# A change to a kernel

A Trainium2 kernel in raw Bass. Each change is traced through the code before it is run; then its result is given, and at the end why.

## The inputs

From the reference program:

~~~python
kernel_name = 'mk_adj_preln_d2_adj_r2_505a44'
~~~

The reference program's inputs, by name, type and shape:

~~~text
x: float32 [4096, 256]
adj: float32 [4096, 4096]
L0_gnn_weight: float32 [256, 256]
L0_gnn_bias: float32 [256]
L0_gnn_node_w: float32 [256, 1]
L0_gnn_edge_w: float32 [256, 256]
L1_gnn_W: float32 [256, 256]
~~~

## The kernel

This version passes the check below. Parts that the changes do not touch are left out, as marked.

~~~python
import math
from contextlib import ExitStack
import concourse.bass as bass
from concourse import mybir
P = 128
ALU = mybir.AluOpType
ACT = mybir.ActivationFunctionType
F32 = mybir.dt.float32
BF16 = mybir.dt.bfloat16
F16 = mybir.dt.float16
I32 = mybir.dt.int32
AX = mybir.AxisListType.X
RMAX = bass.bass_isa.ReduceOp.max
RADD = bass.bass_isa.ReduceOp.add
# ... lines 15 to 20 left out
GB = 4
# ... lines 22 to 27 left out
def gnn_program(nc, x, adj, weight, bias, node_w, edge_w, W1, out):
    N, D = x.shape
    NB = N // P
    NG = NB // GB
# ... lines 32 to 35 left out
    CH = 512
    NCH = N // CH
# ... lines 38 to 41 left out
    UNITS = 2
    HALVES = 4
    UW = N // UNITS
    GT = GB * TILES
    EW = TILES * P
    EXP = 127 + 8
    MASK = -(1 << 23)
    TPC = CH // P
    table_h = nc.dram_tensor("table_h", [N, D], F32, kind="Internal").ap()
    table_y = nc.dram_tensor("table_y", [N, DYP], F32, kind="Internal").ap()
    rows = lambda t: t.rearrange("(b p) d -> p b d", p=P)
    x_r, out_r, th_r, ty_r = rows(x), rows(out), rows(table_h), rows(table_y)
    with ExitStack() as ctx:
        def sb(name, shape, dt=F32):
            return ctx.enter_context(nc.sbuf_tensor(name, shape, dt))
        def sem(name):
            return ctx.enter_context(nc.semaphore(name))
        bank = [ctx.enter_context(nc.psum_tensor(f"bank{i}", [P, CH], F32)) for i in range(8)]
# ... lines 60 to 69 left out
        logit = sb("logit", [P, NB])
        natt = sb("natt", [P, NB])
        alpha = sb("alpha", [P, NB])
        col = sb("col", [P, 24, NB])
        cs = lambda k: col[:, k, :]
        front = sb("front", [P, 3, 2 * GB * D])
        hs = front[:, 1, :].rearrange("p (k b d) -> p k b d", k=2, b=GB)
# ... lines 77 to 85 left out
        def arena(off, *shape, dt=F32):
            n = 1
            for s in shape:
                n *= s
            words = n if dt == F32 else (n + 1) // 2
            v = work[:, off:off + words]
            if dt != F32:
                v = v.bitcast(dt)
            if len(shape) == 2:
                v = v.rearrange("p (a b) -> p a b", a=shape[0])
            if len(shape) == 3:
                v = v.rearrange("p (a b c) -> p a b c", a=shape[0], b=shape[1])
            return v, off + words
# ... lines 99 to 123 left out
        grp = lambda g: bass.ds(g * GB, GB) if not isinstance(g, int) else slice(g * GB, g * GB + GB)
# ... lines 125 to 151 left out
        f0 = Front("f0")
        f0.x_in = [sem(f"f0_x_in{g}") for g in range(NG)]
# ... lines 154 to 161 left out
        def front_scale(d, f, g):
            d.wait_ge(f.sqrt, g + 1)
            d.reciprocal(rstd[:, :], std[:, :])
# ... lines 165 to 167 left out
        def front_std(a, f, g):
            a.wait_ge(f.var, g + 1)
            a.activation(std[:, :], mv[:, :, 1], ACT.Sqrt, bias=eps_t[:, 0:1])
            a.drain().then_inc(f.sqrt, 1)
        def front_norm(a, f, src, g, k):
            a.wait_ge(f.rstd, g + 1)
            a.wait_ge(f.t, GB * (g + 1))
            for b in range(GB):
                a.activation(hs[:, k, b, :], src[:, b, :], ACT.Relu, bias=nmr[:, b:b + 1],
                             scale=rstd[:, b:b + 1]).then_inc(f.h, 1)
        def front_transpose(t, f, g, k):
            t.wait_ge(f.hT, g + 1)
            for b in range(GB):
                t.wait_ge(f.h, GB * g + b + 1)
                for c in range(KD):
                    last = t.transpose(bank[b // 2][:, ((b % 2) * KD + c) * P:((b % 2) * KD + c + 1) * P],
                                       hs[:, k, b, c * P:(c + 1) * P], ident[:, :])
# ... lines 185 to 201 left out
        S1, S2 = cs(0), cs(1)
        MEAN, VAR, STD, RSTD, NMR = (cs(k) for k in range(15, 20))
# ... lines 204 to 213 left out
        def norm_scale(d, f, i):
            d.wait_ge(f.sqrt, i + 1)
            d.reciprocal(RSTD[:, span(i)], STD[:, span(i)])
# ... lines 217 to 219 left out
        def norm_root(a, f, i):
            a.wait_ge(f.var, i + 1)
            a.activation(STD[:, span(i)], VAR[:, span(i)], ACT.Sqrt, bias=eps_t[:, 0:1])
            a.drain().then_inc(f.sqrt, 1)
            a.wait_ge(f.rstd, i + 1)
        def norm_rows(a, f, g):
            for n in range(g * GB, g * GB + GB):
                a.activation(hsA[:, n, :], x1[:, n, :], ACT.Relu, bias=NMR[:, n:n + 1],
# ... lines 228 to 245 left out
        def norm_squares(d, B, g):
            d.wait_ge(B.front.h, GB * (g + 1))
            for b in range(GB):
                n = g * GB + b
                d.tensor_tensor_reduce(out=fs[:, b, :], in0=hsA[:, n, :], in1=hsA[:, n, :], scale=1.0, scalar=0.0,
                                       op0=ALU.mult, op1=ALU.add, accum_out=S1[:, n:n + 1])
# ... lines 252 to 261 left out
        s_ewTc = sem("s_ewTc")
        s_eet = sem("s_eet")
        s_hi = sem("s_hi")
        s_rest = sem("s_rest")
        s_mid = sem("s_mid")
        s_restfree = sem("s_restfree")
        s_th = [sem("s_th0"), sem("s_th1")]
        s_red = sem("s_red")
        s_all = sem("s_all")
        s_negmax = sem("s_negmax")
# ... lines 272 to 277 stand in the diff
        ad, o = arena(o, N)
        pt, o = arena(o, 2, CH)
        stg, o = arena(o, D)
        gT, o = arena(o, KD, P)
        xr, o = arena(o, D)
        ag, o = arena(o, D)
        agT, o = arena(o, KD, P)
        sc, o = arena(o, 8)
        assert o <= WORK, o
        A = {n: sem("ga_" + n) for n in (
            "hn", "staged", "stage_free", "setT", "setTc", "adj", "x", "done", "gT", "gTc", "scores",
            "masked", "max", "exp", "weights", "pt", "ptc", "agg", "aggc", "aggT", "aggTc", "proj")}
        def ga_sp(e):
            e.dma_start(hn, th_r).then_inc(A["hn"], 16)
# ... lines 292 to 296 left out
        def ga_dve(d):
# ... lines 298 to 304 left out
            with d.Fori(0, NB) as i:
# ... lines 306 to 308 left out
                for c in range(NCH):
                    d.wait_ge(A["scores"], NCH * i + c + 1)
                    d.tensor_tensor(em[:, c * CH:(c + 1) * CH], em[:, c * CH:(c + 1) * CH],
# ... lines 312 to 320 left out
                d.reciprocal(sc[:, 3:4], sc[:, 2:3])
# ... lines 322 to 324 left out
                d.tensor_tensor(sc[:, 4:5], sc[:, 3:4], natt[:, bass.ds(i, 1)], ALU.mult)
# ... lines 326 to 329 left out
        def ga_pe(t):
# ... lines 331 to 339 left out
            with t.Fori(0, NB) as i:
# ... lines 341 to 346 left out
                for c in range(NCH):
                    t.wait_ge(A["masked"], NCH * i + c + 1)
                    for k in range(KD):
                        last = t.matmul(bank[c % 2][:, :], gT[:, k, :], hnT[:, k, c * CH:(c + 1) * CH],
# ... lines 351 to 377 left out
        def ga_act(a):
# ... lines 379 to 384 left out
            with a.Fori(0, NB) as i:
# ... lines 386 to 388 left out
                a.activation(em, em, ACT.Exp, bias=sc[:, 1:2], accum_out=sc[:, 2:3]).then_inc(A["exp"], 1)
# ... lines 390 to 396 left out
        adu, o = arena(0, 2, UNITS, UW)
        abf, o = arena(o, HALVES, UW, dt=BF16)
# ... lines 399 to 404 left out
        iow, o = arena(o, EW, dt=F16)
# ... lines 406 to 420 left out
        cnt, o = arena(o, 2, GB, UNITS)
        ends, o = arena(o, 2, GB)
        vt, o = arena(o, GB, 2 * SLOTS + 2, dt=F16)
        oh, o = arena(o, 2 * GT, SLOTS)
        oh = oh.rearrange("p (k n) s -> p k n s", k=2)
        rr, o = arena(o, GT)
        jj, o = arena(o, GT)
        ixf, o = arena(o, 2, GT)
        ee, o = arena(o, 2, GT)
        es, o = arena(o, GB, SLOTS)
        sm, o = arena(o, 6, GB)
        pr, o = arena(o, GB, SLOTS)
        e3, o = arena(o, GT, 4, dt=BF16)
        m3, o = arena(o, GB, 4, dt=BF16)
# ... lines 435 to 440 stand in the diff
        am = flat[:, 2 * GB * D:2 * GB * D + GB * EW].bitcast(BF16).rearrange("p (k b e) -> p k b e", k=2, b=GB)
        spare = flat[:, 2 * GB * D + GB * EW:]
        assert KEY == D
        key = fs[:, 0:2, :]
        aT = spare[:, 2 * KEY:2 * KEY + 2 * D].rearrange("p (k c n) -> p k c n", k=2, c=KD)
        low = spare[:, 2 * KEY + 2 * D:].bitcast(BF16)
        oe = low[:, 0:GT * 3 * SLOTS].rearrange("p (n q s) -> p n q s", q=3, s=SLOTS)
        zeros = low[:, GT * 3 * SLOTS:GT * 3 * SLOTS + GB * SLOTS]
# ... lines 449 to 455 stand in the diff
        last_e = sb("last_e", [P, NB])
        bad = sb("bad", [P, NB])
        badc = sb("badc", [P, 2])
# ... lines 459 to 464 stand in the diff
            "pack",
            "key",
            "nv",
            "start",
# ... lines 469 to 475 stand in the diff
            "exp_g",
            "dot",
            "ohe",
            "es",
            "smax",
            "m3",
            "pexp",
            "mx",
            "den",
            "less",
            "otp",
            "otp_act",
            "agg",
            "aggc",
            "proj",
# ... lines 491 to 496 stand in the diff
            p.iota(iok, pattern=[[1, KEY]], base=0, channel_multiplier=0, allow_small_or_imprecise_dtypes=True)
            p.drain()
            p.iota(posc, pattern=[[P, TILES]], base=0, channel_multiplier=1, allow_small_or_imprecise_dtypes=True)
            p.memset(wid, 0.0)
# ... lines 501 to 506 stand in the diff
                p.affine_select(out=wid[:, m, :], in_=wid[:, m, :], compare_op=ALU.not_equal, fill=float(KEY << m),
                                base=0, pattern=[[-1, P]], channel_multiplier=1)
            p.affine_select(out=upper, in_=upper, compare_op=ALU.is_gt, fill=0.0, base=0, pattern=[[1, P]],
                            channel_multiplier=-1)
            p.drain().then_inc(s_const, 1)
        def load_block(e, n, k):
            if isinstance(n, int) and n < 2:
                rows_n = adj[n * P:(n + 1) * P, :]
            else:
                e.wait_ge(L["conv"], UNITS * (n - 1))
# ... lines 517 to 522 stand in the diff
                    load_block(e, 2 * j + EARLY + n, n)
        def unit_conv(a, g, k, u):
            b, h = u // UNITS, u % UNITS
            a.wait_ge(L["adj"][b % 2], 16 * (2 * g + b // 2 + 1))
            a.wait_ge(L["pack"], UNITS * GB * g + UNITS * b + h + 1)
            a.activation(abf[:, u % HALVES, :], adu[:, b % 2, h, :], ACT.Copy,
# ... lines 529 to 539 stand in the diff
            def body(wd, ls, at_, ag_):
                def conv(u, group):
                    if group:
                        g, k = group
                        if u == 0 and not (isinstance(g, int) and g < 2):
                            a.wait_ge(L["nv"], g - 1)
                        unit_conv(a, g, k, u)
                ahead = (wd[0] + 1, 1 - wd[1]) if wd and not (isinstance(wd[0], int) and wd[0] + 1 >= NG) else None
                def ott(b):
                    if at_:
                        g, k = at_
                        if b == 0:
                            a.wait_ge(L["otp"], g + 1)
                        a.wait_ge(L["ott"], GB * g + b + 1)
                        a.activation(ot[:, b * TILES:(b + 1) * TILES, :],
                                     t6b[:, 0:EW].rearrange("p (q n) -> p q n", q=TILES),
                                     ACT.Copy).then_inc(L["otc"], 1)
                def aggregate(b):
                    if ag_:
                        g, k = ag_
                        a.wait_ge(L["agg"], GB * g + b + 2 * GB + 1)
# ... lines 561 to 570 stand in the diff
                for b in (0, 1):
                    ott(2 * b)
                    ott(2 * b + 1)
                    if n == NG + 2:
                        norm_rows(a, bf.front, 4 + b)
                    aggregate(b)
                if n == NG + 1:
                    norm_root(a, bf.front, 0)
                    for done in BATCHES[0]:
                        norm_rows(a, bf.front, done)
# ... lines 581 to 588 stand in the diff
                    g, k = at_
                    a.wait_ge(L["smax"], g + 1)
                    for b in range(GB):
# ... lines 592 to 599 stand in the diff
                    a.wait_ge(L["agg"], GB * g + 2 * GB)
                    a.wait_ge(L["pexp"], g + 1)
                    for n in range(BY_DVE, GT):
                        last = a.activation(otp[:, n, :], ot[:, n, :], ACT.Copy, scale=pe_[:, n:n + 1])
                    last.then_inc(L["otp_act"], 1)
            staged(a, body, 1)
        def fast_pool(p):
            def body(wd, ls, at_, ag_):
                if ls:
                    g, k = ls
                    p.wait_ge(L["agg"], GB * g + 2)
                    p.wait_ge(L["idx"], g + 1)
                    p.sem_inc(s_go, 1)
                    for n in range(GT):
                        if n == GT // 2:
                            p.wait_ge(L["agg"], GB * g + GB)
                            p.sem_inc(s_go, 1)
                            if isinstance(g, int) and g == NG - 1:
                                spill_totals(p)
                        p.indirect_dma_start(gat[:, k, n, :], None, table_h,
# ... lines 620 to 627 stand in the diff
            staged(p, body, 1)
        ix = ixf.bitcast(I32)
        def fast_flag(p):
            p.wait_ge(L["flag1"], 1)
            p.partition_all_reduce(badc[:, 1:2], badc[:, 0:1], P, RMAX)
            p.drain()
            p.tensor_copy(flag[:, :], badc[:, 1:2])
            p.drain().then_inc(s_flag, 1)
        def general_path(eng, *parts):
            eng.wait_ge(s_flag, 1)
# ... lines 638 to 648 left out
        def unit_pack(t, g, u, banks):
            b, h = u // UNITS, u % UNITS
            into = bank[banks[b % 2]]
            if h == 0:
                t.wait_ge(L["key"], GB * g + b + 1)
                t.matmul(into[:, 0:KEY], idb, iokb, start=True, stop=False)
            t.wait_ge(L["conv"], UNITS * GB * g + UNITS * b + h + 1)
            for m in range(BITS // UNITS):
                mm = h * BITS // UNITS + m
                last = t.matmul(into[:, 0:KEY], wid[:, mm, :], abf[:, u % HALVES, m * KEY:(m + 1) * KEY],
                                start=False, stop=(mm == BITS - 1))
            last.then_inc(L["pack"], 1)
        def early_pe(t):
# ... lines 662 to 669 stand in the diff
            t.sem_inc(L["proj"], 2)
            def body(wd, ls, at_, ag_):
                def pack(u):
                    if wd:
                        unit_pack(t, wd[0], u, (0, 1))
                def proj(b):
                    if not ag_:
                        return
                    g, k = ag_
                    t.wait_ge(L["aggc"], GB * g + b + 1)
# ... lines 680 to 687 left out
                def ott(b):
                    if at_:
                        g, k = at_
                        if b == 0 and not ag_:
# ... lines 692 to 695 left out
                        for q in range(TILES):
                            last = t.transpose(t6b[:, q * P:(q + 1) * P], am[:, k, b, q * P:(q + 1) * P], idb)
                        last.then_inc(L["ott"], 1)
                def aggregate(b, c):
                    if ag_:
                        g, k = ag_
# ... lines 702 to 716 left out
                if ls:
                    t.wait_ge(L["nv"], ls[0] + 1)
                    t.matmul(bank[2][:, 0:GB], upper, nvb, start=True, stop=True).then_inc(L["start"], 1)
                if ag_ and not (isinstance(ag_[0], int) and ag_[0] == 0):
                    t.wait_ge(L["aggc"], GB * ag_[0])
# ... lines 722 to 728 left out
                if ls:
                    g, k = ls
                    for b in range(GB):
                        t.wait_ge(L["m"], GB * g + b + 1)
                        for q in range(TILES):
                            last = t.matmul(bank[2 + b // 2][:, ((b % 2) * TILES + q) * 33:
                                                             ((b % 2) * TILES + q) * 33 + 33],
                                            am[:, k, b, q * P:(q + 1) * P], vt[:, b, 0:33], start=True, stop=True)
# ... lines 737 to 745 left out
                if at_ and ag_:
                    t.wait_ge(L["aggc"], GB * ag_[0] + 2)
                def exp_g(first, last_):
                    if at_:
                        g, k = at_
                        for p in range(first, last_):
                            if p >= 3:
                                t.wait_ge(L["dot"], GT // 2 * g + p - 2)
                            elif p == 0 and ls:
                                t.wait_ge(L["idx"], ls[0] + 1)
                            for n in (2 * p, 2 * p + 1):
                                b, q = n // TILES, n % TILES
                                for c in range(3):
                                    last = t.matmul(bank[EB[p % 3]][:, n % 2 * D:(n % 2 + 1) * D],
                                                    am[:, k, b, q * P:(q + 1) * P],
                                                    gx_b[:, at(g * GB + b), c * D:(c + 1) * D],
                                                    start=(c == 0), stop=(c == 2))
                            last.then_inc(L["exp_g"], 1)
                exp_g(0, GT // 4)
                pack(2)
                pack(3)
                exp_g(GT // 4, GT // 4 + 2)
                pack(4)
                pack(5)
                exp_g(GT // 4 + 2, GT // 2)
                pack(6)
# ... lines 772 to 777 stand in the diff
                    for q in range(TILES):
                        for b in range(GB):
                            n = b * TILES + q
                            for v in range(3):
                                last = t.matmul(bank[2][:, b * SLOTS:(b + 1) * SLOTS], ot[:, n, :], oe[:, n, v, :],
                                                start=False, stop=(q == TILES - 1 and b == GB - 1 and v == 2))
                    last.then_inc(L["es"], 1)
                for b in (2, 3):
                    for c in range(KD):
                        aggregate(b, c)
                proj(2)
                proj(3)
                if at_:
                    t.wait_ge(L["m3"], g + 1)
                    for n in range(GT):
                        last = t.matmul(bank[3][:, n * 4:n * 4 + 3], am[:, k, n // TILES, n % TILES * P:
# ... lines 794 to 799 left out
        def keys(d, g, k, pair, banks):
            bs = (2 * pair, 2 * pair + 1)
            d.wait_ge(L["pack"], UNITS * GB * g + UNITS * (2 * pair + 2) + HALVES)
            d.tensor_copy(ddum[:, :], eps_t[:, :])
            for b in bs:
                d.max(t16[:, k, b, 0:8], bank[banks[b % 2]][:, 0:KEY])
            d.drain()
            for b in bs:
                d.match_replace(key[:, b % 2, :], t16[:, k, b, 0:8], bank[banks[b % 2]][:, 0:KEY], -1.0) \
                    .then_inc(L["key"], 1)
            d.drain()
            for b in bs:
                d.max(t16[:, k, b, 8:16], key[:, b % 2, :])
            d.drain()
        es_sums = bank[2][:, 0:GB * SLOTS].rearrange("p (b s) -> p b s", s=SLOTS)
# ... lines 815 to 829 stand in the diff
                if at_:
                    d.wait_ge(L["es"], at_[0] + 1)
                    d.scalar_tensor_tensor(es, pr, -1e30, es_sums, ALU.mult, ALU.add)
                then(d, d.tensor_copy(ti, t16[:, k, :, :]))
                if at_:
                    d.tensor_reduce(sm[:, 0, :], es, AX, ALU.max)
                then(d, d.tensor_scalar(ti, ti, KEY - 1, None, ALU.bitwise_and))
                if at_:
                    d.tensor_scalar(sm[:, 1, :], sm[:, 0, :], -1.0, None, ALU.mult)
                    d.tensor_copy(m3[:, :, 0], sm[:, 0, :])
                d.tensor_copy(cf, ti)
                if at_:
                    d.drain().then_inc(L["smax"], 1)
                    d.tensor_tensor(sm[:, 4, :], sm[:, 0, :], m3[:, :, 0], ALU.subtract)
                else:
                    d.drain()
                then(d, d.tensor_tensor(wf, t16[:, k, :, :], cf, ALU.subtract))
# ... lines 847 to 849 left out
                if at_:
                    d.tensor_tensor(m3[:, :, 2], sm[:, 4, :], m3[:, :, 1], ALU.subtract)
                    d.drain().then_inc(L["m3"], 1)
                for v in range(BPW):
                    if v + 1 < BPW:
                        d.tensor_tensor(r1, (wf, r1)[v > 0], tp, ALU.subtract)
# ... lines 856 to 867 left out
                d.tensor_scalar(wf, s16, float(KEY), None, ALU.is_ge)
                d.tensor_scalar(tw, s16.bitcast(I32), 23, None, ALU.logical_shift_right)
                d.tensor_reduce(alpha[:, grp(g)], cnt[:, k, :, :], AX, ALU.add)
# ... lines 871 to 875 left out
                d.tensor_tensor(sm[:, 5, :], alpha[:, grp(g)], nv[:, k, :], ALU.not_equal)
                d.tensor_scalar(vt[:, :, 0:SLOTS], tw, EXP, None, ALU.subtract)
                d.tensor_copy(vt[:, :, SLOTS:2 * SLOTS], ti)
                d.drain()
        def fast_dve(d):
            d.memset(zeros, 0.0)
            d.drain()
            d.sem_inc(L["otp"], 1)
            d.sem_inc(L["x1"], 2 * GB)
            bc = lambda v, shape, axis: v.unsqueeze(axis).broadcast_to(shape)
            def edges(g, k):
                d.wait_ge(L["start"], g + 1)
                then(d, d.tensor_copy(ends[:, 0, :], bank[2][:, 0:GB]))
                d.tensor_copy(vt[:, :, 2 * SLOTS:2 * SLOTS + 1].rearrange("p b o -> p (b o)"), ends[:, 0, :])
                d.tensor_copy(first_e[:, grp(g)], ends[:, 0, :])
# ... lines 891 to 902 stand in the diff
                    d.wait_ge(L["v"], 2 * g + v + 1)
                    d.tensor_tensor(rr[:, half].rearrange("p (b q) -> p b q", q=TILES), bc(posc, [P, 2, TILES], 1),
                                    sel[:, :, 32].rearrange("p (b q) -> p b q", q=TILES), ALU.subtract)
                    d.tensor_copy(jt[:, half, :], sel[:, :, SLOTS:2 * SLOTS])
                d.drain()
                for v in range(2):
                    half = slice(v * GT // 2, (v + 1) * GT // 2)
                    sel = bank[2 + v][:, 0:33 * GT // 2].rearrange("p (n s) -> p n s", s=33)
                    d.scalar_tensor_tensor(jt[:, half, :], sel[:, :, 0:SLOTS], float(KEY), jt[:, half, :], ALU.mult,
                                           ALU.add)
                then(d, d.tensor_tensor(oh[:, k, :, :], bc(iok[:, 0:SLOTS], [P, GT, SLOTS], 1),
                                        bc(rr, [P, GT, SLOTS], 2), ALU.is_equal))
# ... lines 915 to 920 left out
            def dots(g, k, first, last):
                for p in range(first, last):
                    for n in (2 * p, 2 * p + 1):
# ... lines 924 to 928 left out
                        dot = d.tensor_tensor_reduce(out=junk[:, n % 4, :], in0=gat[:, k, n, :],
                                                     in1=bank[EB[p % 3]][:, n % 2 * D:(n % 2 + 1) * D],
                                                     scale=1.0, scalar=0.0, op0=ALU.mult, op1=ALU.add,
                                                     accum_out=ee[:, 0, n:n + 1])
                        if n % 2:
                            dot.then_inc(L["dot"], 1)
            def by_slot(g, k):
# ... lines 936 to 938 left out
                d.tensor_tensor(pr, bc(iok[:, 0:SLOTS], [P, GB, SLOTS], 1),
                                bc(nv[:, k, :], [P, GB, SLOTS], 2), ALU.is_ge)
                then(d, d.tensor_tensor(r, e, e3[:, :, 0], ALU.subtract))
                then(d, d.tensor_copy(e3[:, :, 1], r))
                then(d, d.tensor_tensor(e3[:, :, 2], r, e3[:, :, 1], ALU.subtract))
# ... lines 944 to 946 left out
            def row_max(g, k):
# ... lines 948 to 953 left out
                then(d, d.tensor_tensor(sm[:, 4, :], sm[:, 0, :], m3[:, :, 0], ALU.subtract))
                then(d, d.tensor_copy(m3[:, :, 1], sm[:, 4, :]))
                d.tensor_tensor(m3[:, :, 2], sm[:, 4, :], m3[:, :, 1], ALU.subtract)
                d.drain().then_inc(L["m3"], 1)
            def weights(g, k):
                d.wait_ge(L["den"], g + 1)
                d.reciprocal(sm[:, 4, :], sm[:, 2, :])
# ... lines 961 to 963 left out
                d.tensor_tensor(ee[:, 1, :], ee[:, 0, :], ee[:, 1, :], ALU.subtract)
                d.tensor_tensor(sm[:, 3, :], sm[:, 4, :], natt[:, grp(g)], ALU.mult)
                d.drain().then_inc(L["less"], 1)
                d.wait_ge(L["agg"], GB * g + 2 * GB)
                d.wait_ge(L["pexp"], g + 1)
                d.tensor_tensor(otp[:, 0:BY_DVE, :], ot[:, 0:BY_DVE, :],
                                bc(pe_[:, 0:BY_DVE], [P, BY_DVE, P], 2), ALU.mult)
                d.drain().then_inc(L["otp"], 1)
            def new_x(g, k, b):
                d.wait_ge(L["xb"], g + 1)
                d.wait_ge(L["proj"], GB * g + b // 2 * 2 + 4)
                d.scalar_tensor_tensor(x1[:, at(g * GB + b), :],
                                       bank[7 - b // 2][:, b % 2 * D:(b % 2 + 1) * D], sm[:, 3, b:b + 1],
# ... lines 977 to 995 stand in the diff
                if n == NG + 1:
                    spill_places(d)
                if n == NG + 2:
                    norm_columns(d, bf.front, 0)
                    norm_scale(d, bf.front, 1)
                    for done in BATCHES[0]:
                        norm_squares(d, bf, done)
                if ag_:
                    new_x(*ag_, 0)
                    new_x(*ag_, 1)
                if n == NG + 1:
                    norm_scale(d, bf.front, 0)
                if n == NG + 2:
                    norm_squares(d, bf, 4)
                    norm_squares(d, bf, 5)
                if at_:
                    dots(*at_, 0, GT // 4)
                if wd:
                    keys(d, *wd, 0, (0, 1))
                if at_:
                    dots(*at_, GT // 4, GT // 2)
                    by_slot(*at_)
                if wd:
                    keys(d, *wd, 1, (0, 1))
                if wd:
                    edge_list(d, *wd, at_)
                elif at_:
                    row_max(*at_)
                if n == NG:
                    norm_stats(d, 0)
                    norm_stats(d, 1)
                if n == NG + 1:
                    norm_stats(d, 4)
                    norm_stats(d, 5)
# ... lines 1030 to 1035 stand in the diff
                    norm_stats(d, 2)
                    norm_stats(d, 3)
                    d.drain().then_inc(bf.front.var, 1)
                if n == NG + 1:
                    norm_stats(d, 6)
                    d.drain().then_inc(bf.front.var, 1)
            staged(d, body, 1)
            d.drain()
        o = mx_end
        ys, o = arena(o, NB, DYP)
        ys = ys.rearrange("p (g b) d -> p g b d", g=NG)
# ... lines 1047 to 1066 left out
        def then(d, ins):
            d.drain()
# ... lines 1069 to 1071 left out
        def artanh_first(d, i_, y, u, t):
            then(d, d.tensor_scalar(y, i_, CLIP, None, ALU.min))
            then(d, d.tensor_scalar(u, y, -1.0, 1.0, ALU.mult, ALU.add))
            then(d, d.reciprocal(t, u))
            then(d, d.scalar_tensor_tensor(y, y, 2.0, t, ALU.mult, ALU.mult))
            d.tensor_scalar(u, y, 1.0, None, ALU.add)
        def artanh_second(d, o_, y, u, t):
            then(d, d.tensor_scalar(u, u, 1.0, None, ALU.subtract))
            then(d, d.tensor_scalar(t, u, 0.0, None, ALU.is_equal))
            d.tensor_tensor(u, u, t, ALU.add)
            then(d, d.tensor_tensor(o_, o_, t, ALU.add))
            then(d, d.reciprocal(t, u))
            then(d, d.scalar_tensor_tensor(o_, o_, 0.5, t, ALU.mult, ALU.mult))
            then(d, d.tensor_tensor(o_, o_, y, ALU.mult))
        XN, MN, ATH, Z, TH, R, Q, GAM, GR, GM1, T1, T2, T3 = (cs(k) for k in range(2, 15))
        def lengths_dve(d, part):
# ... lines 1088 to 1094 left out
            if part == 2:
                hear(d)
                d.reciprocal(Z, XN)
# ... lines 1098 to 1105 left out
        def mobius_dve(d, c, phase):
# ... lines 1107 to 1110 left out
            if phase == 1:
# ... lines 1112 to 1114 left out
                d.reciprocal(T1, MN)
                then(d, d.tensor_scalar(T2, MN, EPS, None, ALU.is_gt))
                then(d, d.tensor_tensor(T1, T1, T2, ALU.mult))
            if phase == 2:
# ... lines 1119 to 1123 left out
                then(d, d.reciprocal(T1, Q))
                then(d, d.tensor_scalar(GAM, T1, 2.0, 1e-15, ALU.mult, ALU.max))
                d.tensor_tensor(GR, GAM, R, ALU.mult)
                then(d, d.tensor_scalar(GM1, GAM, 1.0, None, ALU.subtract))
# ... lines 1128 to 1135 left out
        at2, o = arena(o, 2, CH)
# ... lines 1137 to 1184 left out
        def squares(d, n):
            v = nom[:, at(n), 0:D]
            d.scalar_tensor_tensor(fs[:, 0, :], v, 0.0, v, ALU.max, ALU.mult, accum_out=SP[:, at(n)])
            d.scalar_tensor_tensor(fs[:, 1, :], v, 0.0, v, ALU.min, ALU.mult, accum_out=SN[:, at(n)])
# ... lines 1189 to 1197 left out
        iow2, o = arena(o, MW, dt=F16)
# ... lines 1199 to 1232 left out
        def spill_counts(d):
            d.tensor_tensor(nva, last_e[:, :], first_e[:, :], ALU.subtract)
            d.drain().then_inc(X["counts"], 1)
        def spill_totals(p):
            p.wait_ge(X["counts"], 1)
            p.partition_all_reduce(total, nva, P, RADD)
            p.drain().then_inc(X["total"], 1)
        def spill_places(d):
# ... lines 1241 to 1243 left out
            then(d, d.tensor_scalar(over, total, float(MW), 0.0, ALU.subtract, ALU.max))
# ... lines 1245 to 1248 left out
            d.tensor_scalar(spill_first, first_e[:, :], float(MW), float(MW), ALU.max, ALU.subtract)
            d.tensor_scalar(spill_last, last_e[:, :], float(MW), float(MW), ALU.max, ALU.subtract)
# ... lines 1251 to 1259 left out
            d.tensor_scalar(place, place, 1.0, None, ALU.subtract)
# ... lines 1261 to 1267 left out
        def spill_moves(v, blocks):
            for n in blocks:
                v.tensor_scalar(move[:, n, :], iow[:, 0:SW], place[:, n:n + 1], None, ALU.is_equal)
# ... lines 1271 to 1312 left out
        def fm_dve(d):
            d.sem_inc(F["m"], 2)
            d.wait_ge(F["const"], 1)
            def mask(n):
                d.wait_ge(F["t"], n + 1)
                d.tensor_scalar(mm1[:, 0:MW], iow2, last_e[:, n:n + 1], None, ALU.is_lt)
                then(d, d.tensor_scalar(mm1[:, MW:CW], iow2[:, 0:SW], spill_last[:, n:n + 1], None, ALU.is_lt))
                d.scalar_tensor_tensor(mm2[:, n % 2, 0:MW], iow2, first_e[:, n:n + 1], mm1[:, 0:MW], ALU.is_ge, ALU.mult)
                d.scalar_tensor_tensor(mm2[:, n % 2, MW:CW], iow2[:, 0:SW], spill_first[:, n:n + 1], mm1[:, MW:CW],
                                       ALU.is_ge, ALU.mult)
# ... lines 1323 to 1356 left out
        def fm_out_sp(e):
            for g in range(NG):
# ... lines 1359 to 1364 left out
                e.dma_start(out_r[:, grp(g), :], x1[:, grp(g), :]).then_inc(F["out"], 16)
# ... lines 1366 to 1422 left out
        SP, SN, F3 = cs(16), cs(17), cs(8)
        ALL = slice(0, NB)
        def midpoint_dve(d, c, phase):
# ... lines 1426 to 1429 left out
            if phase == 0:
                d.drain()
                then(d, d.tensor_scalar(U1, den, 0.0, None, ALU.is_ge))
# ... lines 1433 to 1436 left out
                then(d, d.reciprocal(RD, DN))
# ... lines 1438 to 1442 left out
            if phase == 1:
                hear(d)
                then(d, d.tensor_scalar(U2, R14, 1.0, None, ALU.add))
                then(d, d.reciprocal(WW, U2))
# ... lines 1447 to 1450 left out
            if phase == 2:
                hear(d)
                artanh_second(d, TA, U1, U2, U3)
                d.reciprocal(U1, NN)
# ... lines 1455 to 1463 left out
                d.reciprocal(U1, NN)
# ... lines 1465 to 1478 left out
        def table_sp(e, B):
            for g in range(NG):
                by = [name for name in SCALED_BY if g in SCALED_BY[name]][0]
                e.wait_ge(B.ys[by], SCALED_BY[by].index(g) + 1)
                e.dma_start(ty_r[:, grp(g), :], ys[:, g, :, :]).then_inc(B.tyo, 16)
# ... lines 1484 to 1489 left out
        def out_sp(e, B):
            for g in range(NG):
                e.wait_ge(B.o, GB * (g + 1))
                e.dma_start(out_r[:, grp(g), :], x1[:, grp(g), :]).then_inc(B.out, 16)
# ... lines 1494 to 1505 left out
        def second_act(a, B):
            f = B.front
            for g in range(NG):
                a.wait_ge(B.sq1, g + 1)
                for b in range(GB):
# ... lines 1511 to 1513 left out
                    a.activation(hs[:, g % 2, b, :], bank[2 + b][:, 0:D], ACT.Square, accum_out=S2[:, n:n + 1])
# ... lines 1515 to 1613 left out
        block = ctx.enter_context(nc.Block())
        @block.sync
        def _(e):
            def load(g):
                e.dma_start(x1[:, grp(g), :], x_r[:, grp(g), :]).then_inc(f0.x_in[g], 16)
            load(0)
            e.dma_start(ew, edge_w.rearrange("(c p) d -> p c d", p=P)).then_inc(s_w, 16)
            e.dma_start(nw, node_w.rearrange("(c p) d -> p (c d)", p=P), allow_slow_non_contiguous=True).then_inc(s_w, 16)
            load(1)
            load(2)
# ... lines 1624 to 1642 stand in the diff
            def table(e):
                table_sp(e, bf)
                e.wait_ge(bf.tyo, 16 * NG)
            def back_again(e):
                for used in bf.all:
                    e.sem_clear(used)
                ga_sp(e)
            general_path(e, back_again, table, gm_sp, lambda e: out_sp(e, bf))
        @block.gpsimd
        def _(p):
# ... lines 1653 to 1659 left out
            def split(g, k):
# ... lines 1661 to 1664 left out
                for b in (2, 3, 0, 1):
                    if b == 0:
                        p.wait_ge(s_mid, g + 1)
                    blk = at(g * GB + b)
                    p.tensor_tensor(gx_b[:, blk, 2 * D:3 * D], res[:, k, b, :], gx_b[:, blk, D:2 * D],
                                    ALU.subtract)
                p.drain().then_inc(s_restfree, 1)
            p.sem_inc(s_restfree, 2)
            with p.Fori(0, NG // 2) as j:
                split(2 * j, 0)
# ... lines 1675 to 1683 stand in the diff
                p.wait_ge(s_th[k], 16 * NG // 2)
            fast_pool(p)
            fast_flag(p)
            p.wait_ge(X["places"], 1)
            p.wait_ge(L["agg"], GB * NG + 2 * GB)
            spill_moves(p, range(NB))
            p.drain().then_inc(X["move"], 1)
            table_pool(p, bf)
            fm_pool(p)
            fm_out_pool(p)
            general_path(p, None, lambda p: table_pool(p, bf), None, None)
        @block.scalar
        def _(a):
            a.wait_ge(s_ident, 1)
            def first(st, nm, tr, pd):
                def hi(b):
                    if pd:
                        g, k = pd
                        a.wait_ge(f0.prod, GB * (g + 2) + b + 1)
                        a.activation(gx_b[:, at(g * GB + b), 0:D], bank[2 + b][:, 0:D], ACT.Copy).then_inc(s_hi, 1)
                hi(0)
                if nm:
                    g, k = nm
                    if not isinstance(g, int) or g >= 2:
                        a.wait_ge(s_th[k], 8 * (g - k))
                    front_norm(a, f0, x1[:, grp(g), :], g, k)
                hi(1)
                if st:
                    front_std(a, f0, st[0])
# ... lines 1713 to 1727 left out
        def _(t):
            t.sem_inc(f0.t, 2 * GB)
            t.sem_inc(f0.prod, 2 * GB)
# ... lines 1731 to 1744 left out
            staged(t, front_pe(f0, rhs_g, DY)(t), rolled=False, beside=early_pe(t))
            t.wait_ge(s_hi, NB)
            t.wait_ge(f0.prod_used, NG + 1)
# ... lines 1748 to 1754 left out
        def _(d):
            d.sem_inc(f0.hT, 1)
            d.sem_inc(f0.prod_used, 1)
            def first(st, nm, tr, pd):
                def rest(b):
                    if pd:
# ... lines 1761 to 1764 left out
                        d.tensor_tensor(res[:, k, b, :], bank[2 + b][:, 0:D], gx_b[:, at(g * GB + b), 0:D],
                                        ALU.subtract).then_inc(s_rest, 1)
                        d.tensor_copy(logit[:, at(g * GB + b)], bank[2 + b][:, D:DY])
                if tr:
                    front_hT(d, f0, *tr)
                if nm:
                    front_scale(d, f0, nm[0])
                rest(0)
                if st:
                    g, k = st
                    d.wait_ge(f0.x_in[g], 16)
                    front_stats(d, f0, x1[:, grp(g), :], g)
# ... lines 1777 to 1779 left out
                if pd:
                    d.drain().then_inc(f0.prod_used, 1)
# ... lines 1782 to 1808 left out
~~~

## The check

Each version is built for the chip and then run in the instruction-level simulator with its race detector on. The run must end, and the outputs must be finite and agree with the reference within bounds. A version can fail by a data race, a semaphore race, a deadlock, NaN or inf, wrong values, a read of memory that it has not written, or a refusal by the build. The simulator fills memory that was never written with NaN and refuses most reads of bytes that still belong to an earlier tile.

## Change 1, to the kernel above

~~~diff
--- before.py
+++ after.py
@@ -272,6 +272,7 @@
         s_flag = sem("s_flag")
         s_const = sem("s_const")
         s_exp = sem("s_exp")
+        s_sum = sem("s_sum")
         hn, o = arena(0, NB, D)
         hnT, o = arena(o, KD, N)
         em, o = arena(o, N)
@@ -435,6 +436,7 @@
         pe_, o = arena(o, GT)
         ot, o = arena(o, GT, P, dt=BF16)
         otp, o = arena(o, GT, P)
+        ones, o = arena(o, P)
         assert o <= WORK, o
         xr2 = front[:, 0, :].rearrange("p (k b d) -> p k b d", k=2, b=GB)
         flat = front[:, :, :].rearrange("p a n -> p (a n)")
@@ -449,7 +451,7 @@
         junk = fs[:, 0:4, :]
         flat_fs = fs[:, :, :].rearrange("p a n -> p (a n)")
         assert GB * EW == 2 * TILES * D and GT * SLOTS <= TILES * D
-        am1 = flat_fs.bitcast(BF16).rearrange("p (b e) -> p b e", b=GB)
+        am1 = flat_fs.bitcast(F16).rearrange("p (b e) -> p b e", b=GB)
         jt = flat_fs[:, 0:GT * SLOTS].rearrange("p (n s) -> p n s", s=SLOTS)
         idx = sb("idx", [P, NB * TILES], I32)
         first_e = sb("first_e", [P, NB])
@@ -459,6 +461,7 @@
         ddum = sb("ddum", [P, 1])
         tab = sb("tab", [P, 1])
         flag = sb("flag", [P, 1], I32)
+        exp_sum = bank[2][:, CH - 1:CH]
         t6b = bank[6][:, :].bitcast(BF16)
         L = {n: sem("fa_" + n) for n in (
             "conv",
@@ -469,7 +472,6 @@
             "m",
             "v",
             "idx",
-            "x",
             "xb",
             "ott",
             "otc",
@@ -491,6 +493,7 @@
             "x1",
             "flag1")}
         L["adj"] = [sem(f"fa_adj{n}") for n in range(2)]
+        L["x"] = [sem(f"fa_xr{k}") for k in range(2)]
         L["gat"] = [[sem(f"fa_gat{k}{b}") for b in range(GB)] for k in range(2)]
         def fast_constants(p):
             p.iota(iow, pattern=[[1, EW]], base=0, channel_multiplier=0, allow_small_or_imprecise_dtypes=True)
@@ -501,6 +504,7 @@
             p.tensor_copy(idb, ident[:, :])
             p.tensor_copy(iokb, iok)
             p.memset(upper, 1.0)
+            p.memset(ones, 1.0)
             p.memset(bad[:, :], 0.0)
             p.drain()
             for m in range(BITS):
@@ -517,6 +521,9 @@
                 rows_n = adj[bass.ds(n * P, P), :]
             e.dma_start(adu[:, k, :, :].rearrange("p h n -> p (h n)"), rows_n).then_inc(L["adj"][k], 16)
         EARLY = GB + 2
+        STORED = (1, 2, 4, 6)
+        CONV_AT = (1, 2, 3, 3, 4, 5, 6, 7)
+        PACK_AT = (2, 3, 4, 4, 6, 6, 7, 8)
         def fast_load(e):
             with e.Fori(0, (NB - EARLY) // 2) as j:
                 for n in range(2):
@@ -529,11 +536,14 @@
                          accum_out=cnt[:, k, b, h:h + 1]).then_inc(L["conv"], 1)
         def early_act(a):
             def beside(n):
-                if 1 <= n <= UNITS * GB:
-                    unit_conv(a, 0, 0, n - 1)
+                for u in range(UNITS * GB):
+                    if n == CONV_AT[u]:
+                        unit_conv(a, 0, 0, u)
+                if n == NG + 1:
+                    unit_conv(a, 1, 1, 0)
                 if n == NG + 2:
-                    unit_conv(a, 1, 1, 0)
-                    unit_conv(a, 1, 1, 1)
+                    for u in range(1, HALVES):
+                        unit_conv(a, 1, 1, u)
             return beside
         def fast_act(a):
             a.sem_inc(L["otc"], 1)
@@ -561,10 +571,6 @@
                         a.wait_ge(L["proj"], GB * g + b + 1)
                         a.activation(aT[:, b % 2, :, :].rearrange("p c n -> p (c n)"), bank[4 + b % 2][:, 0:D],
                                      ACT.Copy).then_inc(L["aggc"], 1)
-                if ls and not at_:
-                    a.wait_ge(s_negmax, 1)
-                    a.activation(natt[:, :], logit[:, :], ACT.Exp, bias=cs(1)[:, 1:2], accum_out=cs(0)[:, 2:3])
-                    a.drain().then_inc(s_exp, 1)
                 n = ag_[0] + 3 if ag_ and isinstance(ag_[0], int) else 0
                 if n == NG + 2:
                     norm_root(a, bf.front, 1)
@@ -581,8 +587,14 @@
                     a.activation(tab[:, :], eps_t[:, :], ACT.Exp)
                 if n == NG + 2:
                     norm_rows(a, bf.front, 6)
-                for u in range(2, UNITS * GB):
+                for u in range(HALVES, UNITS * GB):
                     conv(u, wd)
+                conv(0, ahead)
+                conv(1, ahead)
+                if ls and not at_:
+                    a.wait_ge(s_negmax, 1)
+                    a.activation(natt[:, :], logit[:, :], ACT.Exp, bias=cs(1)[:, 1:2], accum_out=cs(0)[:, 2:3])
+                    a.drain().then_inc(s_exp, 1)
                 for b in (2, 3):
                     aggregate(b)
                 if at_:
@@ -592,8 +604,8 @@
                         a.activation(pr[:, b, :], es[:, b, :], ACT.Exp, bias=sm[:, 1, b:b + 1],
                                      accum_out=sm[:, 2, b:b + 1])
                     a.drain().then_inc(L["den"], 1)
-                conv(0, ahead)
-                conv(1, ahead)
+                conv(2, ahead)
+                conv(3, ahead)
                 if at_:
                     a.wait_ge(L["less"], g + 1)
                     a.activation(pe_, ee[:, 1, :], ACT.Exp).then_inc(L["pexp"], 1)
@@ -620,8 +632,10 @@
                                              bass.IndirectOffsetOnAxis(ix[:, k, n:n + 1], 0)) \
                             .then_inc(L["gat"][k][n // TILES], 16)
                     p.wait_ge(L["x1"], GB * g + GB)
-                    p.dma_start(xr2[:, k, :, :], x_r[:, grp(g), :]).then_inc(L["x"], 16)
-                    p.wait_ge(L["x"], 16 * (g + 1))
+                    p.dma_start(xr2[:, k, :, :], x_r[:, grp(g), :]).then_inc(L["x"][k], 16)
+                if at_:
+                    g, k = at_
+                    p.wait_ge(L["x"][k], 8 * (g - k) + 16)
                     for b in range(GB):
                         p.tensor_tensor(xr2[:, k, b, :], xr2[:, k, b, :], bias_bc[:, :], ALU.add)
                     p.drain().then_inc(L["xb"], 1)
@@ -662,8 +676,9 @@
             t.wait_ge(s_const, 1)
             t.sem_inc(L["pack"], HALVES)
             def beside(n):
-                if 2 <= n <= UNITS * GB + 1:
-                    unit_pack(t, 0, n - 2, (6, 7))
+                for u in range(UNITS * GB):
+                    if n == PACK_AT[u]:
+                        unit_pack(t, 0, u, (6, 7))
             return beside
         def fast_pe(t):
             t.sem_inc(L["agg"], 2 * GB)
@@ -772,6 +787,9 @@
                 pack(7)
                 if at_:
                     g, k = at_
+                    if not ag_:
+                        t.wait_ge(s_exp, 1)
+                        t.matmul(exp_sum, ones, cs(0)[:, 2:3], start=True, stop=True).then_inc(s_sum, 1)
                     t.wait_ge(L["ohe"], g + 1)
                     t.wait_ge(L["otc"], GB * g + GB + 1)
                     t.matmul(bank[2][:, 0:GB * SLOTS], ot[:, 0, :], zeros, start=True, stop=False)
@@ -815,15 +833,16 @@
         def early_dve(d):
             d.sem_inc(L["key"], 2)
             def beside(n):
-                if n == 6:
+                if n == 5:
                     keys(d, 0, 0, 0, (6, 7))
+                if n == NG:
+                    keys(d, 0, 0, 1, (6, 7))
                 if n == NG + 1:
-                    keys(d, 0, 0, 1, (6, 7))
+                    edge_list(d, 0, 0, None)
                 if n == NG + 2:
                     d.drain()
                     d.tensor_reduce(cs(0)[:, 0:1], logit[:, :], AX, ALU.max)
                     d.drain().then_inc(s_red, 1)
-                    edge_list(d, 0, 0, None)
             return beside
         def edge_list(d, g, k, at_):
                 ti, tw = ia.bitcast(I32), ib.bitcast(I32)
@@ -891,12 +910,14 @@
                 then(d, d.tensor_tensor(ends[:, 1, :], ends[:, 0, :], nv[:, k, :], ALU.add))
                 d.tensor_copy(last_e[:, grp(g)], ends[:, 1, :])
                 d.scalar_tensor_tensor(bad[:, grp(g)], ends[:, 1, :], float(EW), sm[:, 5, :], ALU.is_gt, ALU.max)
+                d.drain()
+                then(d, d.tensor_scalar(ends[:, :, :], ends[:, :, :], 0.5, None, ALU.subtract))
                 for b in range(GB):
-                    d.tensor_scalar(am1[:, b, :], iow, ends[:, 1, b:b + 1], None, ALU.is_lt)
+                    d.tensor_scalar(am1[:, b, :], iow, ends[:, 0, b:b + 1], ends[:, 1, b:b + 1],
+                                    ALU.max, ALU.min)
                 d.drain()
                 for b in range(GB):
-                    d.scalar_tensor_tensor(am[:, k, b, :], iow, ends[:, 0, b:b + 1], am1[:, b, :],
-                                           ALU.is_ge, ALU.mult).then_inc(L["m"], 1)
+                    d.tensor_tensor(am[:, k, b, :], am1[:, b, :], iow, ALU.is_equal).then_inc(L["m"], 1)
                 for v in range(2):
                     half = slice(v * GT // 2, (v + 1) * GT // 2)
                     sel = bank[2 + v][:, 0:33 * GT // 2].rearrange("p (n s) -> p n s", s=33)
@@ -977,19 +998,14 @@
                                        xr2[:, k, b, :], ALU.mult, ALU.add).then_inc(L["x1"], 1)
             def body(wd, ls, at_, ag_):
                 if ls and not at_:
-                    d.wait_ge(s_all, 1)
-                    d.tensor_scalar(cs(1)[:, 1:2], cs(1)[:, 0:1], -1.0, None, ALU.mult)
-                    d.drain().then_inc(s_negmax, 1)
-                if ls and not at_:
                     for k in (0, 1):
                         d.wait_ge(s_th[k], 16 * NG // 2)
                 if ls:
                     edges(*ls)
-                if at_ and not ag_:
-                    d.wait_ge(s_all, 2)
-                    d.reciprocal(cs(1)[:, 3:4], cs(1)[:, 2:3])
-                    d.drain()
-                    d.tensor_scalar(natt[:, :], natt[:, :], cs(1)[:, 3:4], None, ALU.mult)
+                if ls and not at_:
+                    d.wait_ge(s_all, 1)
+                    d.tensor_scalar(cs(1)[:, 1:2], cs(1)[:, 0:1], -1.0, None, ALU.mult)
+                    d.drain().then_inc(s_negmax, 1)
                 n = ag_[0] + 3 if ag_ and isinstance(ag_[0], int) else 0
                 if n == NG:
                     spill_counts(d)
@@ -1030,6 +1046,11 @@
                 if ag_:
                     new_x(*ag_, 2)
                     new_x(*ag_, 3)
+                if at_ and not ag_:
+                    d.wait_ge(s_sum, 1)
+                    d.reciprocal(cs(1)[:, 3:4], exp_sum)
+                    d.drain()
+                    d.tensor_scalar(natt[:, :], natt[:, :], cs(1)[:, 3:4], None, ALU.mult)
                 if at_:
                     weights(*at_)
                 if n == NG:
@@ -1624,19 +1645,22 @@
             load_block(e, 0, 0)
             load(3)
             load(4)
+            load(5)
+            def store(g, k):
+                e.wait_ge(f0.h, GB * (g + 1))
+                e.dma_start(th_r[:, grp(g), :], hs[:, k, :, :]).then_inc(s_th[k], 16)
+            store(0, 0)
+            load_block(e, 1, 1)
+            load(6)
+            load(7)
             e.dma_start(w0[:, :, :], weight.rearrange("(c p) d -> p c d", p=P)).then_inc(s_w2, 16)
             e.dma_start(w1[:, :, :], W1.rearrange("(c p) d -> p c d", p=P)).then_inc(s_w2, 16)
             e.dma_start(bias_bc[:, :], bias.rearrange("(a d) -> a d", a=1).broadcast_to([P, D])).then_inc(s_w2, 16)
-            for g in range(5, NG):
-                load(g)
-            load_block(e, 1, 1)
-            def store(g, k):
-                e.wait_ge(f0.h, GB * (g + 1))
-                e.dma_start(th_r[:, grp(g), :], hs[:, k, :, :]).then_inc(s_th[k], 16)
-            for g in range(NG):
+            for g in range(1, NG):
                 store(g, g % 2)
-                if g % 2:
-                    load_block(e, g // 2 + 2, g // 2 % 2)
+                if g in STORED:
+                    n = STORED.index(g) + 2
+                    load_block(e, n, n % 2)
             fast_load(e)
             table_sp(e, bf)
             fm_out_sp(e)
@@ -1675,9 +1699,6 @@
                 split(2 * j + 1, 1)
             p.wait_ge(s_red, 1)
             p.partition_all_reduce(cs(1)[:, 0:1], cs(0)[:, 0:1], P, RMAX)
-            p.drain().then_inc(s_all, 1)
-            p.wait_ge(s_exp, 1)
-            p.partition_all_reduce(cs(1)[:, 2:3], cs(0)[:, 2:3], P, RADD)
             p.drain().then_inc(s_all, 1)
             p.wait_ge(s_w2, 48)
             for k in (0, 1):
~~~

### Trace

1. Hunks in order.
 - `s_sum`: new semaphore.
 - `ones`: new arena tile, 128 words.
 - `am1`: bitcast F16 instead of BF16, over `flat_fs`.
 - `exp_sum`: bank 2, column 511.
 - `L["x"]` becomes two semaphores by slot k.
 - `p.memset(ones, 1.0)`.
 - `STORED`, `CONV_AT`, `PACK_AT`: schedules of early conversions, packs and adjacency loads.
 - `early_act`: four units of group 1 instead of two.
 - `fast_act`: the Exp of `logit` moves after the conversions; body conversions are 4 to 7, then ahead 0 to 3.
 - `fast_pool`: the bias add moves from the `ls` stage to the `at_` stage.
 - `early_pe`: packs follow `PACK_AT`.
 - `fast_pe`: a ones matmul into `exp_sum`.
 - `early_dve`: keys at n=5 and NG, `edge_list` at NG+1.
 - `edges`: the mask becomes clamp and compare.
 - DVE body: negmax after `edges`; natt scaled from `exp_sum`.
 - Sync: loads and stores reordered.
 - gpsimd: the second all-reduce is removed.

2. Sizes. `assert KEY == D` and `GB * EW == 2 * TILES * D` give D=256. A unit has BITS//UNITS slices of KEY columns of UW; with `float(KEY << m)` and a shift of 23, BITS=16, UW=2048, N=4096 and NG=8 fit. The front space is 6144 words: 2048 for `xr2`, 512·TILES for `am`, 1024 for the 2·KEY words skipped and `aT`, and 96·TILES+32 for `oe` and `zeros`. TILES is therefore at most 5, and EW at most 640.

3. Mask: does F16 round the half-integers onto an integer? `iow` reaches at most 639. Below 1024 F16 has steps of 0.5 or finer, so start−0.5 and end−0.5 are exact wherever they matter. For start 3, end 5: columns 0 to 2 become 2.5, 3 and 4 stay, 5 and above become 4.5. `is_equal` gives 1 at 3 and 4. For nv=0, all become s−0.5 and none match. A start beyond EW gives a value above every `iow`. Values agree with the old mask.

4. Does the in-place `ends` subtraction damage another reader? The copies to `vt`, `first_e`, `last_e`, and the `bad` test, precede `d.drain()`; the `then` helper drains after its instruction. The clamp has two fp32 pointer scalars, which the Trainium skill permits when they share a dtype. The compare has two SBUF inputs on all partitions. This closes.

5. Early loads. Block n waits `conv >= 2*(n-1)`.
 - Block 2 (after store 1): conv 2, units 0 and 1 at n=1 and 2.
 - Block 3 (after store 2): conv 4, reached at n=3.
 - Block 4 (after store 4): conv 6, n=5.
 - Block 5 (after store 6): conv 8, n=7.
 Their consumers are units 4 (n=4), 6 (n=6), group 1 unit 0 (n=9) and unit 2 (n=10). Store g waits `f0.h` from ACT stage n=g+1, so every producer is earlier on ACT. The semaphores `16*(2g+b//2+1)` give 48 for group 1 on both slots: blocks 0, 2, 4 and 1, 3, 5. ACT's own wait for store 5 (group 7, n=8) follows conv 6 at n=5. No cycle.

6. Weights now follow `store(0, 0)`. Could that block group 0? Its `f0.h` needs x, the statistics and `f0.t`, pre-incremented by 2*GB; no printed wait on `s_w2` precedes it. Some engine prologues are left out.

7. Early packs. The pre-increment is 4, so unit u's conversion waits for unit u−4's pack. Unit 4 (ACT n=4) needs unit 0 (PE n=2); unit 7 (n=7) needs unit 3 (n=4). Keys pair 0 waits `pack` 8, units 0 to 3, PE n=4, on DVE n=5. Unit 4 on PE n=6 needs key 3 from that. Pair 1 waits 12: unit 7, PE n=8, DVE n=8. The old pair 1 also used the same n as its last pack. Group 1 unit 3 waits pack 12, also PE n=8. `edge_list` at n=9 follows both key pairs; pack 12 implies all eight `cnt` columns.

8. Steady conversions. Unit 2 of the ahead group needs pack of unit 6, unit 3 needs unit 7. ACT reaches them after waiting `smax`, which needs `es`, which PE issues after `pack(7)`. Units 0 and 1 need `pack(4)` and `pack(5)`, fed by units 4 and 5 just converted and by keys pair 0. PE `aggregate(2, ...)` comes after those packs, so ACT waiting before its own `aggregate(2)` makes no cycle. Adjacency block 4g+5 waits conv 8(g+1), complete after `conv(7, wd)`. This closes.

9. Exp sum order. Trip 1: DVE runs `edges(0)`, waits `s_all` 1, increments `s_negmax`; gpsimd sends `s_all` after `s_red` from early n=10. ACT then writes `natt` and `cs(0)[:, 2:3]` and increments `s_exp`. Trip 2: PE waits `s_exp`, multiplies by `ones` (written before `s_const`, on which PE waits), increments `s_sum`; DVE scales `natt` before `weights`. The ones matmul sums partitions and broadcasts, replacing the all-reduce. The removed `s_all` 2 wait went with its increment in the printed code.

10. `xr2`. The DMA for group g goes out in its `ls` trip; the add waits `8*(g-k)+16`: g=0 gives 16, g=1 gives 16, g=2 gives 32, g=7 gives 64, the exact totals per slot. DVE's `new_x` needs `xb >= g+1` one trip later. Pool's `ls(g+1)` waits x1 of group g−1, whose `xb` was sent in the preceding trip. Slot reuse is guarded by `x1`. No cycle; the split semaphore prevents two DMAs in flight from mixing counts.

11. Bank 2. Does the ones matmul disturb an accumulation? Its `start=True` clears bits over the whole bank but leaves data. The next group, `es`, starts itself, and its columns 0 to 63 do not touch 511. The sel reads finished: `exp_g` waited `idx`. Whether `EB` contains bank 2 is left out; if so, column 511 would be written while the last dots read it, since `ohe` is waited only afterwards. The `idx` wait and the `aggc` wait before `exp_g` fit a set of banks 3, 4 and 5, leaving bank 2 out, without proving it.

12. DVE reads `exp_sum` after `edge_list(2)`. PE's next trip writes `bank[2][:, 0:GB]` after `nv >= 3`, incremented inside `edge_list`. No printed wait places that write after the reciprocal. The bytes differ (columns 0 to 3 against 511), so the sum survives; the bank is shared, and the Trainium skill says simultaneous access by two engines to a bank and quadrant collides. The start matmul is four columns, and PE can issue it as soon as `nv` arrives; DVE still has three or more operations and a drain before the reciprocal, if `nv` is sent in the omitted lines ahead of `sm[:, 5, :]`. Overlap in time is thus unlikely, yet unforbidden. The sel matmuls wait `m` from the next `edges`, after the reciprocal.

13. Space: `ones` adds 512 bytes per partition under the WORK assertion; the total cannot be formed.

14. Weighing. Values, counts and waits of the rescheduling close. The riskiest access is the DVE read of `exp_sum`: its data is ordered by `d.wait_ge(s_sum, 1)` and nothing printed overwrites column 511 before it, while the bank neighbour in step 12 is the remaining possible fault. The forecast is a pass, with a data race in bank 2 as the main alternative.

Verdict before the run: it passes the check (chance of passing: 63 in 100).

### Result

The version failed with a data race.

~~~text
PsumBankConflict: PSUM bank conflict (core 0): DVE READ(bank2) and the earlier PE WRITE(bank2) both use PSUM bank 2, partitions 0-31, and nothing orders them: the earlier instruction is PE instruction #545 and engine DVE is only synchronized with PE instructions through #524.
Prior Instruction I-3853 :  PE Matmult wait:S[fa_nv]>=R[PE_tmp_3850] out=[dt.float32@bank2_set:[[512, 128], [1, 4]]] in=[dt.bfloat16@work_set+50330:[[60480, 128], [1, 4]], dt.bfloat16@work_set+47488:[[60480, 128], [1, 128]]] start_tensor_calc=True stop_tensor_calc=True tile_size=(128, 128) tile_position=(0, 0)  update:S[fa_start]++1
Current Instruction I-7714 : DVE Reciprocal wait:S[s_sum]>=1 out=[dt.float32@col_set+35:[[768, 128], [1, 1]]] in=[dt.float32@bank2_set+511:[[512, 128], [1, 1]]] 
~~~

## Trying a fix

Step 12 found it: DVE's Reciprocal of `bank2_set+511` knows PE only through #524, while the `fa_nv` matmul, #545, wrote the first four columns of bank 2. The read must follow `es` and precede the `nv` signal, hence directly before `edge_list`; any earlier would meet the `es` matmuls.

~~~diff
--- before.py
+++ after.py
@@ -1034,4 +1034,10 @@
                 if wd:
                     keys(d, *wd, 1, (0, 1))
+                if at_ and not ag_:
+                    d.wait_ge(s_sum, 1)
+                    d.wait_ge(L["es"], at_[0] + 1)
+                    d.reciprocal(cs(1)[:, 3:4], exp_sum)
+                    d.drain()
+                    d.tensor_scalar(natt[:, :], natt[:, :], cs(1)[:, 3:4], None, ALU.mult)
                 if wd:
                     edge_list(d, *wd, at_)
@@ -1047,9 +1053,4 @@
                     new_x(*ag_, 2)
                     new_x(*ag_, 3)
-                if at_ and not ag_:
-                    d.wait_ge(s_sum, 1)
-                    d.reciprocal(cs(1)[:, 3:4], exp_sum)
-                    d.drain()
-                    d.tensor_scalar(natt[:, :], natt[:, :], cs(1)[:, 3:4], None, ALU.mult)
                 if at_:
                     weights(*at_)
~~~

The `es` wait orders the reciprocal after PE's last write to bank 2 in this trip, and the next one waits for `nv`, sent from the later `edge_list`. `es` clears written-bits but keeps column 511. No cycle appears: `ohe` comes from `by_slot`, already issued, and `edge_list` itself began with the same `es` wait. The remaining risk is a second fault in the rescheduled stages that this early stop hid. Chance of passing: 82 in 100.

The patched version passed the check.

The pass confirms that reading `exp_sum` between `es` and `edge_list` removes the conflict. The patch cures it by order; it was not run on a chip. "any earlier would meet the `es` matmuls" is too strong: ahead of `by_slot`, likely the source of `ohe`, the `s_sum` wait would do. That `by_slot` sends `ohe` and `edge_list` sends `nv` was guessed from left-out lines. `edge_list` now starts after the scaling of `natt`.

## Why change 1 failed

The deciding rule is in the message and in the PSUM page of the Trainium skill: exclusion goes by bank and 32-partition quadrant, so disjoint columns do not help. Before the change the sum came from an all-reduce into `cs(1)[:, 2:3]`, outside PSUM.

On a chip, that page says, overlapping accesses raise `PSUM_COLLISION` and mostly return wrong data to the reader, which would corrupt `natt`. Whether they overlap in a given execution was not run.

The trace in hindsight. Step 12 found the exact pair and wrote "No printed wait places that write after the reciprocal", then let it go as "unlikely, yet unforbidden". The false move was to weigh elapsed time: "DVE still has three or more operations and a drain before the reciprocal". Those operations order nothing between PE and DVE, and a race detector looks for an ordering, not for an overlap in one schedule. That sufficed to forecast the bank conflict, once `nv` was taken to be raised inside `edge_list`, as the step itself did.

Step 14 named the pair as the main alternative but ranked it too low. `d.wait_ge(s_sum, 1)` protects the data only from the earlier side.

Step 11's open question about `EB` and bank 2 brought no report. The patched version keeps the ones matmul in its place in bank 2 and passes.

To carry over. When a value is parked in a spare column of a shared PSUM bank, find every read or write of any column of that bank, in the same 32-partition quadrants, by an engine other than the reader, and the wait that orders it before or after the read. If only timing separates the two, forecast a bank conflict.
